# A change to a kernel

A Trainium2 kernel in Tile for eight cores. Each change is traced through the code before it is run; then its result is given, and at the end why.

## The inputs

From the reference program:

~~~python
kernel_name = 'mk_seq_postln_d1_jaxref_r4_c9b5e2'
~~~

The reference program's inputs, by name, type and shape, before any split over the cores:

~~~text
L0_attn_x: bfloat16 [8, 2048, 256]
L0_attn_Wq: bfloat16 [256, 256]
L0_attn_bq: bfloat16 [256]
L0_attn_Wk: bfloat16 [256, 256]
L0_attn_bk: bfloat16 [256]
L0_attn_Wv: bfloat16 [256, 256]
L0_attn_bv: bfloat16 [256]
L0_attn_Wo: bfloat16 [256, 256]
L0_attn_bo: bfloat16 [256]
L0_attn_rw: bfloat16 [16, 16, 64]
L0_ffn_Wg: bfloat16 [256, 1024]
L0_ffn_bg: bfloat16 [1024]
L0_ffn_Wu: bfloat16 [256, 1024]
L0_ffn_bu: bfloat16 [1024]
L0_ffn_Wd: bfloat16 [1024, 256]
L0_ffn_bd: bfloat16 [256]
L0_ffn_Wq: bfloat16 [256, 512]
L0_ffn_keys: bfloat16 [4, 64, 2, 64]
L0_ffn_down_embed: bfloat16 [1024, 256]
L0_ffn_up_embed: bfloat16 [1024, 256]
~~~

## The kernel

This version passes the check below.

~~~python
import concourse.bass as bass
import concourse.tile as tile
from concourse import mybir
from concourse.masks import make_identity
F32 = mybir.dt.float32
BF16 = mybir.dt.bfloat16
I32 = mybir.dt.int32
ALU = mybir.AluOpType
ACTF = mybir.ActivationFunctionType
AX = mybir.AxisListType
def input_shard_spec():
    return {"L0_attn_x": (("core_a", "core_b", "hbm"), None, None)}
def kernel(tc: tile.TileContext, ins: dict, outs: list) -> None:
    nc = tc.nc
    out = outs[0][:]
    x_in = ins["L0_attn_x"][:]
    A = lambda n: ins["L0_attn_" + n][:]
    Fi = lambda n: ins["L0_ffn_" + n][:]
    V, S, P, T = nc.vector, nc.scalar, nc.gpsimd, nc.tensor
    EPS = 1e-6
    LNEPS = 1e-5
    from contextlib import ExitStack
    with ExitStack() as st:
        pool = lambda name, bufs: st.enter_context(tc.sbuf_pool(name=name, bufs=bufs))
        psum = lambda name, bufs: st.enter_context(tc.psum_pool(name=name, bufs=bufs))
        cp = pool("const", 1)
        px = pool("px", 3)
        p2 = pool("p2", 2)
        pa_st = ExitStack()
        pa = pa_st.enter_context(tc.sbuf_pool(name="pa", bufs=1))
        pa3 = pa_st.enter_context(tc.sbuf_pool(name="pa3", bufs=3))
        ps_mm = psum("ps_mm", 4)
        ps_y = psum("ps_y", 1)
        ps_sm = psum("ps_sm", 2)
        ps_g = psum("ps_g", 1)
        MM = lambda: ps_mm.tile([128, 512], F32, name="mm", tag="mm")
        SM = lambda shape, dt, name: ps_sm.tile(shape, dt, name=name, tag="sm")
        Y2 = lambda: ps_y.tile([128, 512], F32, name="yy2", tag="yy2")
        warm = cp.tile([128, 1], F32, name="warm")
        P.memset(warm[:], 0.0)
        warm2 = cp.tile([128, 1], F32, name="warm2")
        S.activation(out=warm2[:], in_=warm[:], func=ACTF.Silu)
        wz = cp.tile([128, 128], BF16, name="wz")
        V.memset(wz[:], 0.0)
        wp_ = ps_y.tile([128, 512], F32, name="yy2", tag="yy2")
        for _ in range(22):
            T.matmul(wp_[:, 0:128], wz[:], wz[:], start=True, stop=True)
        x_sb = pa.tile([128, 16, 256], BF16, name="x_sb")
        xv = x_in[0].rearrange("(p t) d -> p t d", t=16)
        wk = cp.tile([128, 2, 256], BF16, name="wk")
        wv = cp.tile([128, 2, 256], BF16, name="wv")
        wq = cp.tile([128, 2, 256], BF16, name="wq")
        wo = cp.tile([128, 2, 256], BF16, name="wo")
        rwl = pa.tile([128, 2, 64], BF16, name="rwl")
        brow = cp.tile([128, 2, 256], BF16, name="brow")
        bcol_in = pa.tile([32, 128], BF16, name="bcol_in")
        bk_in = pa.tile([2, 128], BF16, name="bk_in")
        wg = cp.tile([128, 2, 1024], BF16, name="wg")
        wu = cp.tile([128, 2, 1024], BF16, name="wu")
        de = cp.tile([128, 8, 256], BF16, name="de")
        ue = cp.tile([128, 8, 256], BF16, name="ue")
        wd = cp.tile([128, 8, 256], BF16, name="wd")
        wfq = pa.tile([128, 2, 4, 2, 64], BF16, name="wfq")
        keys = pa.tile([128, 2, 128], BF16, name="keys")
        ident = cp.tile([128, 128], BF16, name="ident")
        make_identity(nc, ident[:])
        bvb = pa.tile([128, 256], BF16, name="bvb")
        cen = cp.tile([128, 2, 256], BF16, name="cen")
        P.memset(cen[:], -1.0 / 256)
        for dc in range(2):
            V.tensor_tensor(out=cen[:, dc, dc * 128:dc * 128 + 128], in0=cen[:, dc, dc * 128:dc * 128 + 128],
                            in1=ident[:], op=ALU.add)
        V.memset(brow[:], 0.0)
        w2 = lambda a: a.rearrange("(c p) e -> p c e", p=128)
        vec = lambda a: a.rearrange("(c p) -> c p", p=128)
        ld = nc.sync.dma_start
        ld2 = nc.scalar.dma_start
        ld(out=x_sb[:, 0:4, :], in_=xv[:, 0:4, :])
        ld2(out=wk[:], in_=w2(A("Wk")))
        ld(out=bk_in[:], in_=vec(A("bk")))
        ld2(out=bcol_in[16:18, :], in_=vec(A("bq")))
        ld(out=x_sb[:, 4:8, :], in_=xv[:, 4:8, :])
        ld2(out=rwl[:], in_=A("rw").rearrange("(c h) e f -> (h e) c f", c=2))
        ld(out=wv[:], in_=w2(A("Wv")))
        ld2(out=bcol_in[0:8, :], in_=vec(Fi("bg")))
        ld2(out=bcol_in[8:16, :], in_=vec(Fi("bu")))
        ld(out=x_sb[:, 8:12, :], in_=xv[:, 8:12, :])
        ld(out=wq[:], in_=w2(A("Wq")))
        ld(out=x_sb[:, 12:16, :], in_=xv[:, 12:16, :])
        ld(out=bvb[:], in_=A("bv").partition_broadcast(128))
        ld(out=wo[:], in_=w2(A("Wo")))
        ld(out=brow[0:1, 0, :], in_=A("bo").unsqueeze(0))
        ld(out=brow[0:1, 1, :], in_=Fi("bd").unsqueeze(0))
        ld(out=keys[:], in_=w2(Fi("keys").rearrange("h k p n -> (h k) (p n)")))
        for dc in range(2):
            src = Fi("Wq")[dc * 128:(dc + 1) * 128, :].rearrange("d (p h n) -> d p h n", p=2, h=4)
            for pp in range(2):
                ld(out=wfq[:, dc, :, pp, :], in_=src[:, pp])
        ld(out=de[:], in_=w2(Fi("down_embed")))
        ld(out=wg[:], in_=w2(Fi("Wg")))
        ld(out=wu[:], in_=w2(Fi("Wu")))
        ld(out=wd[:], in_=w2(Fi("Wd")))
        ld(out=ue[:], in_=w2(Fi("up_embed")))
        hm_i = cp.tile([128, 8], I32, name="hm_i")
        P.iota(hm_i[:], [[-16, 8]], base=0, channel_multiplier=1)
        hm1 = cp.tile([128, 8], BF16, name="hm1")
        hm = cp.tile([128, 8], BF16, name="hm")
        V.tensor_scalar(out=hm1[:], in0=hm_i[:], scalar1=0.0, scalar2=None, op0=ALU.is_ge)
        V.scalar_tensor_tensor(out=hm[:], in0=hm_i[:], scalar=15.0, in1=hm1[:], op0=ALU.is_le, op1=ALU.mult)
        rwb = cp.tile([128, 2, 8, 64], BF16, name="rwb")
        rwf = rwb[:].rearrange("p c h f -> p c (h f)")
        ones0 = cp.tile([128, 128], BF16, name="ones0")
        P.memset(ones0[:], 0.0)
        P.memset(ones0[0:1, :], 1.0)
        epsc = cp.tile([128, 128], BF16, name="epsc")
        P.memset(epsc[:], EPS)
        kvm = cp.tile([128, 8, 34], BF16, name="kvm")
        P.memset(kvm[:], 0.0)
        P.memset(kvm[0:64, :, 0:16], 1.0)
        P.memset(kvm[0:64, :, 32:33], 1.0)
        P.memset(kvm[64:128, :, 16:32], 1.0)
        P.memset(kvm[64:128, :, 33:34], 1.0)
        kio = cp.tile([128, 512], I32, name="kio")
        P.iota(kio[:], [[0, 8], [1, 64]], base=0, channel_multiplier=0)
        iotaJ = cp.tile([128, 128, 2], BF16, name="iotaJ")
        P.iota(iotaJ[:], [[1, 128], [0, 2]], base=0, channel_multiplier=0, allow_small_or_imprecise_dtypes=True)
        mhalf = cp.tile([128, 4], F32, name="mhalf")
        P.memset(mhalf[:], -0.5)
        iota8 = cp.tile([128, 8, 32], BF16, name="iota8")
        P.iota(iota8[:], [[1, 8], [0, 32]], base=0, channel_multiplier=0, allow_small_or_imprecise_dtypes=True)
        tokm = cp.tile([128, 4, 32], BF16, name="tokm")
        P.memset(tokm[:], 0.0)
        for q in range(4):
            P.memset(tokm[32 * q:32 * q + 32, q, :], 1.0)
        BG = lambda c: bcol[:, c:c + 1]
        BU = lambda c: bcol[:, 8 + c:9 + c]
        BQ = lambda m: bcol[:, 16 + m:17 + m]
        BK = lambda m: bkcol[:, m:m + 1]
        fold = pa.tile([128, 8, 128], F32, name="fold")
        def centre(w, n):
            h = 128
            P.tensor_tensor(out=fold[:, 0:n, 0:h], in0=w[:, :, 0:h], in1=w[:, :, h:2 * h], op=ALU.add)
            while h > 1:
                h //= 2
                P.tensor_tensor(out=fold[:, 0:n, 0:h], in0=fold[:, 0:n, 0:h], in1=fold[:, 0:n, h:2 * h], op=ALU.add)
            P.tensor_scalar(out=fold[:, 0:n, 0:1], in0=fold[:, 0:n, 0:1], scalar1=-1.0 / 256, scalar2=None, op0=ALU.mult)
            P.tensor_tensor(out=w[:], in0=w[:], in1=fold[:, 0:n, 0:1].to_broadcast([128, n, 256]), op=ALU.add)
        centre(wo, 2)
        centre(brow, 2)
        centre(wd, 8)
        centre(ue, 8)
        xT = cp.tile([128, 2, 2048], BF16, name="xT")
        vext = pa.tile([128, 16, 8, 34], BF16, name="vext")
        P.memset(vext[:, :, :, 32:34], 1.0)
        bcol = cp.tile([128, 18], F32, name="bcol")
        bkcol = cp.tile([128, 2], F32, name="bkcol")
        kvm2 = cp.tile([128, 8, 34], BF16, name="kvm2")
        P.memset(kvm2[:, :, 32:34], 0.0)
        epsn = cp.tile([128, 8, 2], BF16, name="epsn")
        P.memset(epsn[:], 1.0 / 128)
        kvx = ps_g.tile([128, 8, 34], F32, name="kvx", tag="g")
        deT = cp.tile([128, 2, 1024], BF16, name="deT")
        keyT = cp.tile([128, 2, 128], BF16, name="keyT")
        wfqT = cp.tile([128, 4, 256], BF16, name="wfqT")
        wsim = cp.tile([128, 2, 512], BF16, name="wsim")
        kvb = cp.tile([128, 8, 34], BF16, name="kvb")
        dp = st.enter_context(tc.tile_pool(name="land", bufs=1, space=bass.MemoryType.DRAM))
        every = [dp.tile([8, 128, 1024], BF16, name="every0"), dp.tile([8, 128, 512], BF16, name="every1")]
        lastland = [cp.tile([128, 8, 256], BF16, name="ll%d" % t) for t in range(4)]
        ET = mybir.EngineType
        qTs, qps = {}, {}
        def q_chunks(b, PS=None, dve=()):
            bs = slice(b * 512, b * 512 + 512)
            def qT_piece(m):
                if m == 0:
                    qTs[b] = p2.tile([128, 2, 512], BF16, name="qT")
                    qps[b] = p2.tile([128, 8, 512], BF16, name="qp")
                pp = (PS or MM)()
                for dc in range(2):
                    T.matmul(pp[:], wq[:, dc, m * 128:m * 128 + 128], xT[:, dc, bs], start=dc == 0, stop=dc == 1)
                S.activation(out=qTs[b][:, m, :], in_=pp[:], func=ACTF.Identity, bias=BQ(m), scale=1.0)
            def qp_piece(pr):
                m, r = pr // 4, pr % 4
                pp = (PS or MM)()
                T.matmul(pp[:], rwf[:, m, r * 128:r * 128 + 128], qTs[b][:, m, :], start=True, stop=True)
                if pr in dve:
                    V.tensor_scalar(out=qps[b][:, pr, :], in0=pp[:], scalar1=0.0, scalar2=None, op0=ALU.max)
                else:
                    S.activation(out=qps[b][:, pr, :], in_=pp[:], func=ACTF.Relu)
            return [lambda m=m: qT_piece(m) for m in range(2)] + [lambda p=p: qp_piece(p) for p in range(8)]
        def x_transpose(b):
            bs = slice(b * 512, b * 512 + 512)
            tp = SM([128, 2, 512], BF16, "tp")
            for t in range(4):
                for dc in range(2):
                    T.transpose(tp[:, dc, t * 128:t * 128 + 128], x_sb[:, 4 * b + t, dc * 128:dc * 128 + 128], ident[:])
            if b == 0:
                for dc in range(2):
                    V.tensor_copy(out=xT[:, dc, bs], in_=tp[:, dc])
            else:
                S.copy(out=xT[:, :, bs], in_=tp[:])
        kTs = {}
        def k_proj(b, m):
            bs = slice(b * 512, b * 512 + 512)
            if m == 0:
                kTs[b] = pa.tile([128, 2, 512], BF16, name="kT%d" % (b % 2))
            pp = MM()
            for dc in range(2):
                T.matmul(pp[:], wk[:, dc, m * 128:m * 128 + 128], xT[:, dc, bs], start=dc == 0, stop=dc == 1)
            S.activation(out=kTs[b][:, m, :], in_=pp[:], func=ACTF.Identity, bias=BK(m), scale=1.0)
        def v_pair(tt0):
            vp = Y2()
            for u in range(2):
                for dc in range(2):
                    T.matmul(vp[:, u * 256:u * 256 + 256], xT[:, dc, (tt0 + u) * 128:(tt0 + u) * 128 + 128], wv[:, dc, :],
                             start=dc == 0, stop=dc == 1)
            S.activation(out=vext[:, tt0:tt0 + 2, :, 0:32].rearrange("p t a b -> p (t a) b"),
                         in_=vp[:].rearrange("p (a b) -> p a b", b=32), func=ACTF.Copy)
        kpts = {}
        def k_feat(tt):
            b, t = tt // 4, tt % 4
            kpts[tt] = pa3.tile([128, 2, 4, 128], BF16, name="kpt")
            for m in range(2):
                pp = MM()
                T.matmul(pp[:], kTs[b][:, m, t * 128:t * 128 + 128], rwf[:, m, :], start=True, stop=True)
                V.tensor_scalar(out=kpts[tt][:, m].rearrange("p r f -> p (r f)"), in0=pp[:], scalar1=0.0, scalar2=EPS,
                                op0=ALU.max, op1=ALU.add)
        def kv_acc(tt):
            for pr in range(8):
                T.matmul(kvx[:, pr, :], kpts[tt][:, pr // 4, pr % 4, :], vext[:, tt, pr, :],
                         start=(tt == 0 and pr == 0), stop=tt == 15, skip_group_check=True)
        def wsim_part(dc, pp):
            wp = MM()
            for h in range(4):
                T.matmul(wp[:, h * 64:h * 64 + 64], wfqT[pp * 64:pp * 64 + 64, h, dc * 128:dc * 128 + 128],
                         keyT[pp * 64:pp * 64 + 64, h // 2, (h % 2) * 64:(h % 2) * 64 + 64], start=True, stop=True)
            (V.tensor_copy if dc else S.copy)(out=wsim[:, dc, pp * 256:pp * 256 + 256], in_=wp[:, 0:256])
        def deT_part(dc, half):
            tp = ps_mm.tile([128, 4, 128], BF16, name="tp2", tag="mm")
            for c in range(4):
                T.transpose(tp[:, c, :], de[:, half * 4 + c, dc * 128:dc * 128 + 128], ident[:])
            V.tensor_copy(out=deT[:, dc, half * 512:half * 512 + 512], in_=tp[:].rearrange("p a b -> p (a b)"))
        with tc.manual_schedule(engines={ET.PE, ET.Activation, ET.DVE}):
            x_transpose(0)
            bct = SM([128, 32], BF16, "bct")
            T.transpose(bct[:, 0:2], bk_in[:], ident[0:2, 0:2])
            V.tensor_copy(out=bkcol[:], in_=bct[:, 0:2])
            k_proj(0, 0)
            k_proj(0, 1)
            for c in range(2):
                V.tensor_tensor(out=rwb[:, c], in0=rwl[:, c].unsqueeze(1).to_broadcast([128, 8, 64]),
                                in1=hm[:].unsqueeze(2).to_broadcast([128, 8, 64]), op=ALU.mult)
            q0 = q_chunks(0, lambda: SM([128, 512], F32, "qps"))
            for tt in range(16):
                b = tt // 4
                if tt % 2 == 0:
                    v_pair(tt)
                if b < 3:
                    if tt % 4 == 1:
                        x_transpose(b + 1)
                    elif tt % 4 == 2:
                        k_proj(b + 1, 0)
                    elif tt % 4 == 3:
                        k_proj(b + 1, 1)
                    elif tt == 4:
                        bct = SM([128, 32], BF16, "bct")
                        T.transpose(bct[:, 0:18], bcol_in[0:18, :], ident[0:18, 0:18])
                        V.tensor_copy(out=bcol[:], in_=bct[:, 0:18])
                        q0.pop(0)()
                    elif tt == 8:
                        q0.pop(0)()
                else:
                    q0.pop(0)()
                k_feat(tt)
                if b == 3:
                    q0.pop(0)()
                if tt >= 2:
                    kv_acc(tt - 2)
            V.tensor_tensor(out=kvm2[:, :, 0:32], in0=bvb[:].rearrange("p (a b) -> p a b", b=32), in1=kvm[:, :, 0:32],
                            op=ALU.mult)
            kv_acc(14)
            tp = SM([128, 2, 128], BF16, "tp3")
            for c in range(2):
                T.transpose(tp[:, c, :], keys[:, c, :], ident[:])
            S.copy(out=keyT[:], in_=tp[:])
            kv_acc(15)
            t1 = pa.tile([128, 8, 34], F32, name="t1")
            V.tensor_tensor(out=t1[:], in0=kvm2[:], in1=kvx[:, :, 32:33].to_broadcast([128, 8, 34]), op=ALU.mult)
            kvf = pa.tile([128, 8, 34], F32, name="kvf")
            V.tensor_tensor(out=kvf[:], in0=kvx[:], in1=kvm[:], op=ALU.mult)
            V.tensor_tensor(out=kvb[:], in0=kvf[:], in1=t1[:], op=ALU.add)
            tp = SM([128, 4, 256], BF16, "tp4")
            for h in range(4):
                for dc in range(2):
                    T.transpose(tp[:, h, dc * 128:dc * 128 + 128], wfq[:, dc, h].rearrange("d p n -> d (p n)"), ident[:])
            S.copy(out=wfqT[:], in_=tp[:])
        pa_st.close()
        p3 = st.enter_context(tc.sbuf_pool(name="p3", bufs=3, reuse_waits="tile"))
        p4 = st.enter_context(tc.sbuf_pool(name="p4", bufs=4, reuse_waits="tile"))
        p5 = st.enter_context(tc.sbuf_pool(name="p5", bufs=2, reuse_waits="tile"))
        def ln_stats(yp):
            sq = p3.tile([128, 256], BF16, name="sq")
            ss = p3.tile([128, 1], F32, name="ss")
            S.activation(out=sq[:], in_=yp, func=ACTF.Square, accum_out=ss[:])
            rs = p3.tile([128, 1], F32, name="rs")
            P.tensor_scalar(out=rs[:], in0=ss[:], scalar1=1.0 / 256, scalar2=LNEPS, op0=ALU.mult, op1=ALU.add)
            P.tensor_tensor(out=rs[:], in0=rs[:], in1=mhalf[:, 0:1], op=ALU.pow)
            return rs[:]
        def ln_pair(b, ts):
            B = blk[b]
            mv = p3.tile([128, 2, 2], F32, name="mvp")
            for i, t in enumerate(ts):
                bst = p3.tile([128, 6], F32, name="bst")
                V.bn_stats(out=bst[:], in_=B.yp[t])
                V.bn_aggr(out=mv[:, i, :], in_=bst[:])
            rs = p3.tile([128, 2], F32, name="rsp")
            P.tensor_scalar(out=rs[:], in0=mv[:, :, 1], scalar1=LNEPS, scalar2=None, op0=ALU.add)
            P.tensor_tensor(out=rs[:], in0=rs[:], in1=mhalf[:, 0:2], op=ALU.pow)
            for i, t in enumerate(ts):
                B.ln[t] = rs[:, i:i + 1]
        class Blk:
            pass
        blk = [Blk() for _ in range(4)]
        def A1p(b, t):
            B = blk[b]
            if t == 0:
                B.ob = p2.tile([128, 4, 256], BF16, name="obf")
                B.oT = p2.tile([128, 2, 512], BF16, name="oT")
                B.x1 = p2.tile([128, 4, 256], BF16, name="x1")
                B.x1T = px.tile([128, 2, 512], BF16, name="x1T")
                B.tv = p2.tile([128, 2, 16, 8], F32, name="tv")
                B.yp, B.ln, B.at, B.sp = {}, {}, {}, {}
            qp = qps[b]
            if b == 0 and t >= 2:
                at = ps_mm.tile([128, 8, 34], F32, name="atm", tag="mm")
            else:
                at = SM([128, 8, 34], F32, "at")
            T.matmul(at[:], epsc[:], kvb[:], start=True, stop=False, skip_group_check=True)
            T.matmul(at[:, :, 32:34], epsc[:], epsn[:], start=False, stop=False, skip_group_check=True)
            for pr in range(8):
                T.matmul(at[:, pr, :], qp[:, pr, t * 128:t * 128 + 128], kvb[:, pr, :], start=False, stop=pr == 7,
                         skip_group_check=True)
            B.at[t] = at
        def A1v(b, t):
            B = blk[b]
            at = B.at[t]
            rn = p3.tile([128, 8, 2], F32, name="rn")
            V.reciprocal(out=rn[:], in_=at[:, :, 32:34])
            V.tensor_tensor(out=B.ob[:, t, :].rearrange("p (a h d) -> p a h d", a=8, h=2),
                            in0=at[:, :, 0:32].rearrange("p a (h d) -> p a h d", h=2),
                            in1=rn[:].unsqueeze(3).to_broadcast([128, 8, 2, 16]), op=ALU.mult)
        def A2(b, t):
            B = blk[b]
            tp = SM([128, 2, 128], BF16, "tpo")
            for dc in range(2):
                T.transpose(tp[:, dc, :], B.ob[:, t, dc * 128:dc * 128 + 128], ident[:])
            S.copy(out=B.oT[:, :, t * 128:t * 128 + 128], in_=tp[:])
        def A3p(b, t):
            B = blk[b]
            gs = slice(b * 512 + t * 128, b * 512 + t * 128 + 128)
            GB = lambda: ps_g.tile([128, 512], F32, name="gb", tag="g")
            YS = lambda: SM([128, 512], F32, "ys")
            yp = (MM if b else (Y2, GB, YS, YS)[t])()[:, 0:256]
            T.matmul(yp, ones0[:], brow[:, 0, :], start=True, stop=False)
            for dc in range(2):
                T.matmul(yp, xT[:, dc, gs], cen[:, dc, :], start=False, stop=False)
            for dc in range(2):
                T.matmul(yp, B.oT[:, dc, t * 128:t * 128 + 128], wo[:, dc, :], start=False, stop=dc == 1)
            B.yp[t] = yp
        def A3v(b, t):
            blk[b].ln[t] = ln_stats(blk[b].yp[t])
        def A3b(b, t):
            B = blk[b]
            rs = B.ln[t]
            S.activation(out=B.x1[:, t, :], in_=B.yp[t], func=ACTF.Copy, scale=rs)
        def A4(b, t):
            B = blk[b]
            if b == 0:
                tp = ps_mm.tile([128, 2, 128], BF16, name="tpm", tag="mm")
            else:
                tp = SM([128, 2, 128], BF16, "tpo")
            for dc in range(2):
                T.transpose(tp[:, dc, :], B.x1[:, t, dc * 128:dc * 128 + 128], ident[:])
            (V.tensor_copy if b == 1 else S.copy)(out=B.x1T[:, :, t * 128:t * 128 + 128], in_=tp[:])
        def A5p(b, t):
            B = blk[b]
            sp = SM([128, 512], F32, "sim")
            for dc in range(2):
                T.matmul(sp[:], B.x1T[:, dc, t * 128:t * 128 + 128], wsim[:, dc, :], start=dc == 0, stop=dc == 1)
            B.sp[t] = sp
        def A5v(b, t):
            B = blk[b]
            sp = B.sp[t]
            pk = p5.tile([128, 512], I32, name="pk")
            V.scalar_tensor_tensor(out=pk[:], in0=sp[:].bitcast(I32), scalar=-64, in1=kio[:],
                                   op0=ALU.bitwise_and, op1=ALU.bitwise_or)
            pkf = pk[:].bitcast(F32)
            for pp in range(2):
                for h in range(4):
                    V.max(out=B.tv[:, pp, t * 4 + h, :], in_=pkf[:, (pp * 4 + h) * 64:(pp * 4 + h) * 64 + 64])
        def A1(b, t):
            A1p(b, t)
            A1v(b, t)
        def A3(b, t):
            A3p(b, t)
            A3v(b, t)
        def A5(b, t):
            A5p(b, t)
            A5v(b, t)
        SEGS = [(0, 1, 8, 0), (1, 2, 4, 8), (2, 4, 2, 12), (4, 8, 1, 16)]
        def K1(b):
            B = blk[b]
            tv = B.tv
            ti = p2.tile([128, 2, 16, 8], I32, name="ti")
            V.tensor_scalar(out=ti[:], in0=tv[:].bitcast(I32), scalar1=63, scalar2=None, op0=ALU.bitwise_and)
            tx = p2.tile([128, 16, 8], I32, name="tx")
            V.tensor_scalar(out=tx[:], in0=ti[:, 0], scalar1=64, scalar2=1023, op0=ALU.mult, op1=ALU.min)
            B.cv = p2.tile([128, 16, 20], F32, name="cv")
            B.cj = p2.tile([128, 16, 20], I32, name="cj")
            for (a0, a1, nb, off) in SEGS:
                na = a1 - a0
                shp = [128, 16, na, nb]
                P.tensor_tensor(out=B.cv[:, :, off:off + na * nb].rearrange("p g (a b) -> p g a b", a=na),
                                in0=tv[:, 0, :, a0:a1].unsqueeze(3).to_broadcast(shp),
                                in1=tv[:, 1, :, 0:nb].unsqueeze(2).to_broadcast(shp), op=ALU.add)
                V.tensor_tensor(out=B.cj[:, :, off:off + na * nb].rearrange("p g (a b) -> p g a b", a=na),
                                in0=tx[:, :, a0:a1].unsqueeze(3).to_broadcast(shp),
                                in1=ti[:, 1, :, 0:nb].unsqueeze(2).to_broadcast(shp), op=ALU.bitwise_or)
        def K2(b):
            B = blk[b]
            cpk = p2.tile([128, 16, 20], I32, name="cpk")
            V.scalar_tensor_tensor(out=cpk[:], in0=B.cv[:].bitcast(I32), scalar=-1024, in1=B.cj[:],
                                   op0=ALU.bitwise_and, op1=ALU.bitwise_or)
            B.sel = p2.tile([128, 16, 8], F32, name="sel")
            for g in range(16):
                V.max(out=B.sel[:, g, :], in_=cpk[:, g, :].bitcast(F32))
            B.df = p2.tile([128, 16, 8], F32, name="df")
            V.tensor_tensor(out=B.df[:], in0=B.sel[:], in1=B.sel[:, :, 0:1].to_broadcast([128, 16, 8]), op=ALU.subtract)
        def K3(b):
            B = blk[b]
            si = B.sel[:].rearrange("p a b -> p (a b)").bitcast(I32)
            li = p2.tile([128, 128], I32, name="li")
            V.tensor_scalar(out=li[:], in0=si, scalar1=127, scalar2=None, op0=ALU.bitwise_and)
            hi = p2.tile([128, 128], I32, name="hi")
            V.tensor_scalar(out=hi[:], in0=si, scalar1=7, scalar2=7, op0=ALU.logical_shift_right, op1=ALU.bitwise_and)
            lb = p2.tile([128, 128], BF16, name="lb")
            P.tensor_copy(out=lb[:], in_=li[:])
            hb = p2.tile([128, 128], BF16, name="hb")
            P.tensor_copy(out=hb[:], in_=hi[:])
            B.lb, B.hb = lb, hb
        def K4(b):
            B = blk[b]
            lb, hb = B.lb, B.hb
            B.lT = p2.tile([128, 4, 32], BF16, name="lT")
            hT = p2.tile([128, 4, 32], BF16, name="hT")
            V.transpose(B.lT[:].rearrange("p a b -> p (a b)"), lb[:])
            V.transpose(hT[:].rearrange("p a b -> p (a b)"), hb[:])
            sm = p2.tile([128, 16], F32, name="smx")
            V.tensor_reduce(out=sm[:], in_=B.ex[:], axis=AX.X, op=ALU.add)
            rc = p2.tile([128, 16], F32, name="rc")
            V.reciprocal(out=rc[:], in_=sm[:])
            pb = p2.tile([128, 16, 8], BF16, name="pb")
            V.tensor_tensor(out=pb[:], in0=B.ex[:], in1=rc[:].unsqueeze(2).to_broadcast([128, 16, 8]), op=ALU.mult)
            pT = p2.tile([128, 4, 32], BF16, name="pT")
            V.transpose(pT[:].rearrange("p a b -> p (a b)"), pb[:].rearrange("p a b -> p (a b)"))
            B.X = p2.tile([128, 4, 8, 32], BF16, name="X")
            V.tensor_tensor(out=B.X[:], in0=hT[:].unsqueeze(2).to_broadcast([128, 4, 8, 32]),
                            in1=iota8[:].unsqueeze(1).to_broadcast([128, 4, 8, 32]), op=ALU.is_equal)
            B.pm = p2.tile([128, 4, 4, 32], BF16, name="pm")
            P.tensor_tensor(out=B.pm[:], in0=pT[:].unsqueeze(2).to_broadcast([128, 4, 4, 32]),
                            in1=tokm[:].unsqueeze(1).to_broadcast([128, 4, 4, 32]), op=ALU.mult)
            B.Y, B.XP = {}, {}
        def onehot(b, s):
            B = blk[b]
            t, hh = s // 2, s % 2
            free = {5: "wg", 6: "wu", 7: "deT"}
            if b == 3 and s in free:
                Y = cp.tile([128, 8, 128, 2], BF16, name=free[s])
            else:
                Y = p4.tile([128, 8, 128, 2], BF16, name="Y")
            lv = B.lT[:, t, hh * 16:hh * 16 + 16].rearrange("p (a b) -> p a b", b=2).unsqueeze(2)
            V.tensor_tensor(out=Y[:], in0=lv.to_broadcast([128, 8, 128, 2]),
                            in1=iotaJ[:].unsqueeze(1).to_broadcast([128, 8, 128, 2]), op=ALU.is_equal)
            B.Y[s] = Y
        def xprod(b, s):
            B = blk[b]
            t, hh = s // 2, s % 2
            if hh == 0:
                B.XP[t] = p3.tile([128, 8, 4, 32], BF16, name="XP")
            cs = slice(4 * hh, 4 * hh + 4)
            (V if hh and (b < 3 or t < 2) else P).tensor_tensor(out=B.XP[t][:, cs], in0=B.X[:, t, cs].unsqueeze(2).to_broadcast([128, 4, 4, 32]),
                            in1=B.pm[:, t].unsqueeze(1).to_broadcast([128, 4, 4, 32]), op=ALU.mult)
        def guz_gu(b, c):
            B = blk[b]
            if c == 0:
                B.hid = p2.tile([128, 8, 512], BF16, name="hid")
                B.Sz = p2.tile([128, 8, 512], BF16, name="Sz")
                B.ot = p2.tile([128, 4, 256], BF16, name="ot")
                B.y2, B.ln2, B.Pt, B.G = {}, {}, {}, {}
            cs_ = slice(c * 128, c * 128 + 128)
            x1T = B.x1T
            gp = MM()
            for dc in range(2):
                T.matmul(gp[:], wg[:, dc, cs_], x1T[:, dc, :], start=dc == 0, stop=dc == 1)
            sg = p3.tile([128, 512], BF16, name="sg")
            S.activation(out=sg[:], in_=gp[:], func=ACTF.Silu, bias=BG(c), scale=1.0)
            up = MM()
            for dc in range(2):
                T.matmul(up[:], wu[:, dc, cs_], x1T[:, dc, :], start=dc == 0, stop=dc == 1)
            us = p3.tile([128, 512], BF16, name="us")
            S.activation(out=us[:], in_=up[:], func=ACTF.Identity, bias=BU(c), scale=1.0)
            P.tensor_tensor(out=B.hid[:, c, :], in0=us[:], in1=sg[:], op=ALU.mult)
        def guz_z(b, c):
            B = blk[b]
            zp = MM()
            for dc in range(2):
                T.matmul(zp[:], deT[:, dc, c * 128:c * 128 + 128], B.x1T[:, dc, :], start=dc == 0, stop=dc == 1)
            S.activation(out=B.Sz[:, c, :], in_=zp[:], func=ACTF.Silu)
        def Gp(b, s):
            B = blk[b]
            t, hh = s // 2, s % 2
            if hh == 0:
                B.Pt[t] = p2.tile([128, 8, 4, 2, 16], BF16, name="Pt")
            if b < 3 or s == 0:
                G = ps_g.tile([128, 8, 4, 16], F32, name="G", tag="g")
            else:
                G = ps_mm.tile([128, 8, 4, 16], F32, name="G", tag="mm")
            for i in range(16):
                T.matmul(G[:, :, :, i], B.Y[s][:, i // 2, :, i % 2], B.XP[t][:, :, :, hh * 16 + i], start=True, stop=True)
            B.G[s] = G
            if b >= 2:
                B.G[s] = p5.tile([128, 8, 4, 16], BF16, name="gs")
                S.copy(out=B.G[s][:], in_=G[:])
        def Gv(b, s):
            B = blk[b]
            t, hh = s // 2, s % 2
            Szv = B.Sz[:].rearrange("p c (t q h s) -> p c t q h s", t=4, q=4, h=2)
            V.tensor_tensor(out=B.Pt[t][:, :, :, hh, :], in0=B.G[s][:], in1=Szv[:, :, t, :, hh, :], op=ALU.mult)
        def y2_mlp(b, t):
            B = blk[b]
            ts = slice(t * 128, t * 128 + 128)
            YS = lambda: SM([128, 512], F32, "ys")
            yp = (YS if b == 3 and t != 1 else Y2)()[:, 0:256]
            T.matmul(yp, ones0[:], brow[:, 1, :], start=True, stop=False)
            for dc in range(2):
                T.matmul(yp[:, dc * 128:dc * 128 + 128], B.x1T[:, dc, ts], ident[:], start=False, stop=False)
            for c in range(8):
                T.matmul(yp, B.hid[:, c, ts], wd[:, c, :], start=False, stop=False)
            B.y2[t] = yp
        def y2_exp(b, t):
            B = blk[b]
            yp = B.y2[t]
            for c in range(8):
                T.matmul(yp, B.Pt[t][:, c].rearrange("p q h s -> p (q h s)"), ue[:, c, :], start=False, stop=c == 7)
        def y2_v(b, t):
            blk[b].ln2[t] = ln_stats(blk[b].y2[t])
        def ln2_apply(b, t):
            B = blk[b]
            rs = B.ln2[t]
            S.activation(out=B.ot[:, t, :], in_=B.y2[t], func=ACTF.Copy, scale=rs)
        grp = [list(range(8))]
        cch = []
        outr = out.rearrange("r (p t) d -> r p t d", t=16)
        outp = out.rearrange("r (p t) d -> p r t d", t=16)
        lands = []
        def send(cc, i, land, b, t0, t1):
            ot = blk[b].ot[:, t0:t1, :].rearrange("p t d -> p (t d)")
            T0, T1 = 4 * b + t0, 4 * b + t1
            in_dram = any(land is e for e in every)
            if in_dram:
                land = land[:]
            inc = cc.remote_dma_broadcast_einops(land, ot, remote_sem=cc.sems[i],
                                                 repeat="R p f -> S R p f" if in_dram else "R p f -> S p R f")
            cc.wait_inc(cc.sems[i], inc, acquire=[land])
            if in_dram:
                ld(out=outr[:, :, T0:T1, :].rearrange("r p t d -> r p (t d)"), in_=land)
            else:
                ld(out=outp[:, :, T0:T1, :].rearrange("p r t d -> p r (t d)"), in_=land)
        def send_first():
            with tc.collective(replica_groups=grp, shared_outs=[every[0][:]], sems=1) as cc:
                send(cc, 0, every[0], 0, 0, 4)
        def open_sends():
            lands.extend([cp.tile([128, 8, 512], BF16, name="xT"), p2.tile([128, 8, 512], BF16, name="qp"),
                          p2.tile([128, 2, 8, 256], BF16, name="qp")])
            cm = tc.collective(replica_groups=grp, shared_outs=[e[:] for e in every[1:] + lands + lastland], sems=9)
            cch.append((cm, cm.__enter__()))
        def send_tile(t):
            send(cch[0][1], 4 + t, lastland[t][:], 3, t, t + 1)
        def expk(b):
            B = blk[b]
            B.ex = p2.tile([128, 16, 8], F32, name="ex")
            S.activation(out=B.ex[:], in_=B.df[:], func=ACTF.Exp)
        with tc.manual_schedule(engines={ET.PE, ET.Activation, ET.DVE, ET.Pool}):
            q1 = q_chunks(1, dve=range(8))
            nq = lambda: q1.pop(0)()
            for t in range(4):
                A1p(0, t)
            A1v(0, 0)
            A1v(0, 1)
            A2(0, 0)
            A1v(0, 2)
            A2(0, 1)
            A3p(0, 0)
            A1v(0, 3)
            A2(0, 2)
            A3p(0, 1)
            A2(0, 3)
            nq()
            A3p(0, 2)
            A3p(0, 3)
            ln_pair(0, (0, 1))
            ln_pair(0, (2, 3))
            A3b(0, 0)
            A3b(0, 1)
            nq()
            for i in range(2):
                wsim_part(0, i)
            A4(0, 0)
            A4(0, 1)
            nq()
            deT_part(0, 0)
            A3b(0, 2)
            A3b(0, 3)
            nq()
            for i in range(2):
                wsim_part(1, i)
            A4(0, 2)
            A4(0, 3)
            nq()
            deT_part(1, 0)
            nq()
            for p in range(-1, 3):
                qn = q_chunks(p + 3, dve=()) if p + 3 < 4 else []
                a = p + 2 if p < 2 else None
                for k in range(8):
                    t, hh = k // 2, k % 2
                    def qpop():
                        for _ in range(2 if k >= 6 else 1):
                            if qn:
                                qn.pop(0)()
                    inA = lambda i: a is not None and 0 <= i < 4
                    if p == 1 and k == 7:
                        open_sends()
                    if p >= 0:
                        Gp(p, k)
                    if k < 4:
                        A5p(p + 1, k)
                    if p < 0 and k == 0:
                        guz_gu(0, 0)
                        for _ in range(2):
                            nq()
                        guz_z(0, 0)
                        for _ in range(2):
                            nq()
                    if inA(k):
                        A1p(a, k)
                    if p < 0 and 1 <= k < 3:
                        deT_part(k - 1, 1)
                    if hh == 0:
                        if t > 0 and p >= 0:
                            y2_v(p, t - 1)
                        elif t == 0 and p > 0:
                            y2_v(p - 1, 3)
                    if inA(k - 3):
                        A3v(a, k - 3)
                    if inA(k - 4):
                        A4(a, k - 4)
                    if p >= 0 or k > 0:
                        guz_gu(p + 1, k)
                    if k == 5:
                        expk(p + 1)
                    if inA(k - 1):
                        A2(a, k - 1)
                    if inA(k - 3):
                        A3b(a, k - 3)
                    if p >= 0 and hh == 1:
                        y2_mlp(p, t)
                    if p >= 0 or k > 0:
                        guz_z(p + 1, k)
                    qpop()
                    if p >= 0 and k == 0:
                        Gv(p, k)
                    if inA(k):
                        A1v(a, k)
                    if p >= 0 and k > 0:
                        Gv(p, k)
                    if k < 4:
                        A5v(p + 1, k)
                    if inA(k - 2):
                        A3p(a, k - 2)
                    if p >= 0 and hh == 1:
                        y2_exp(p, t)
                    if k == 3:
                        K1(p + 1)
                    elif k == 4:
                        K2(p + 1)
                        K3(p + 1)
                    elif k == 6:
                        K4(p + 1)
                    if p >= 0 and k < 6:
                        xprod(p, k + 2)
                        onehot(p, k + 2)
                    elif k >= 6:
                        xprod(p + 1, k - 6)
                        onehot(p + 1, k - 6)
                    if hh == 0:
                        if t > 0 and p >= 0:
                            ln2_apply(p, t - 1)
                        elif t == 0 and p > 0:
                            ln2_apply(p - 1, 3)
                    elif k == 1 and p == 1:
                        send_first()
                    elif k == 1 and p == 2:
                        send(cch[0][1], 0, lands[0][:], 1, 0, 2)
                        send(cch[0][1], 1, every[1], 1, 2, 4)
                    elif k == 5 and p == 2:
                        send(cch[0][1], 2, lands[1][:], 2, 0, 2)
                    elif k == 7 and p == 2:
                        send(cch[0][1], 3, lands[2][:, 0], 2, 2, 3)
            def one(s):
                if s < 8:
                    onehot(3, s)
            def two(t):
                xprod(3, 2 * t)
                xprod(3, 2 * t + 1)
            xprod(3, 2)
            Gp(3, 0)
            Gp(3, 1)
            y2_v(2, 3)
            one(2)
            xprod(3, 3)
            Gv(3, 0)
            y2_mlp(3, 0)
            Gp(3, 2)
            Gv(3, 1)
            one(3)
            ln2_apply(2, 3)
            send(cch[0][1], 8, lands[2][:, 1], 2, 3, 4)
            two(2)
            two(3)
            one(4)
            Gv(3, 2)
            y2_mlp(3, 1)
            y2_exp(3, 0)
            Gp(3, 3)
            one(5)
            Gv(3, 3)
            Gp(3, 4)
            y2_v(3, 0)
            y2_mlp(3, 2)
            one(6)
            Gv(3, 4)
            ln2_apply(3, 0)
            send_tile(0)
            y2_exp(3, 1)
            Gp(3, 5)
            one(7)
            Gv(3, 5)
            y2_v(3, 1)
            ln2_apply(3, 1)
            send_tile(1)
            y2_mlp(3, 3)
            Gp(3, 6)
            Gv(3, 6)
            Gp(3, 7)
            Gv(3, 7)
            y2_exp(3, 2)
            y2_v(3, 2)
            ln2_apply(3, 2)
            send_tile(2)
            y2_exp(3, 3)
            y2_v(3, 3)
            ln2_apply(3, 3)
            send_tile(3)
            cch[0][0].__exit__(None, None, None)
~~~

## The check

Each version is built for the chip and then run in the instruction-level simulator with its race detector on. The run must end, and the outputs must be finite and agree with the reference within bounds. A version can fail by a data race, a semaphore race, a deadlock, NaN or inf, wrong values, a read of memory that it has not written, or a refusal by the build. The simulator fills memory that was never written with NaN and refuses most reads of bytes that still belong to an earlier tile. Tile gives a tile its slot at its first write; tiles of one tag take their slots in the order in which the code first writes them, while other ready work may be reordered; a deadlock over slots is found when the kernel is built.

## Change 1, to the kernel above

~~~diff
--- before.py
+++ after.py
@@ -630,7 +630,7 @@
             deT_part(1, 0)
             nq()
             for p in range(-1, 3):
-                qn = q_chunks(p + 3, dve=()) if p + 3 < 4 else []
+                qn = q_chunks(p + 3, dve=(2, 3, 5, 7) if p < 0 else ()) if p + 3 < 4 else []
                 a = p + 2 if p < 2 else None
                 for k in range(8):
                     t, hh = k // 2, k % 2
@@ -638,6 +638,14 @@
                         for _ in range(2 if k >= 6 else 1):
                             if qn:
                                 qn.pop(0)()
+                    def kst():
+                        if k == 3:
+                            K1(p + 1)
+                        elif k == 4:
+                            K2(p + 1)
+                            K3(p + 1)
+                        elif k == 6:
+                            K4(p + 1)
                     inA = lambda i: a is not None and 0 <= i < 4
                     if p == 1 and k == 7:
                         open_sends()
@@ -677,6 +685,8 @@
                         y2_mlp(p, t)
                     if p >= 0 or k > 0:
                         guz_z(p + 1, k)
+                    if p < 0 and k >= 4:
+                        kst()
                     qpop()
                     if p >= 0 and k == 0:
                         Gv(p, k)
@@ -690,13 +700,8 @@
                         A3p(a, k - 2)
                     if p >= 0 and hh == 1:
                         y2_exp(p, t)
-                    if k == 3:
-                        K1(p + 1)
-                    elif k == 4:
-                        K2(p + 1)
-                        K3(p + 1)
-                    elif k == 6:
-                        K4(p + 1)
+                    if p >= 0 or k < 4:
+                        kst()
                     if p >= 0 and k < 6:
                         xprod(p, k + 2)
                         onehot(p, k + 2)
~~~

### Trace

1. The diff by hunk.
 - Hunk 1: in trip p=-1, `q_chunks(2, ...)` gets `dve=(2, 3, 5, 7)`. Those pieces of `qps[2]` (tag `qp`, pool `p2`) leave PSUM tag `mm` through `V.tensor_scalar` instead of a ScalarE Relu. The other trips keep `dve=()`.
 - Hunk 2: defines `kst()`, which calls K1 at k=3, K2 and K3 at k=4, and K4 at k=6.
 - Hunk 3: for p<0 and k>=4, calls `kst()` between `guz_z` and `qpop`.
 - Hunk 4: the old place now calls it only for `p >= 0 or k < 4`.

2. Is each stage called exactly once per trip? With p=-1, K1 runs at k=3 through hunk 4 (3<4), and K2, K3 and K4 run at k=4 and k=6 through hunk 3. With p>=0 everything stays in the old place. `kst` reads `p` and `k` in the iteration that defines it, and neither has moved on by the call. The argument to the stage functions is `p + 1` as before.

3. Is the new vector instruction legal? `V.tensor_scalar(out=qps[b][:, pr, :], in0=pp[:], scalar1=0.0, scalar2=None, op0=ALU.max)` reads one fp32 [128,512] PSUM bank and writes bf16 to SBUF. It has one PSUM input and no PSUM write, so the PSUM page's limits on the Vector engine (at most one PSUM tensor input, 4-byte writes to PSUM) are kept. `max(x, 0)` rounded to bf16 equals the Relu it replaces, so values do not move.

4. Which piece falls where? The list of ten is two qT pieces and then qp 0 to 7. `qpop` takes one piece for k=0..5 and two for k=6,7, ten in all. So k=0 is qT0, k=1 qT1, k=2 qp0, k=3 qp1, k=4 qp2 (V), k=5 qp3 (V), k=6 qp4 (S) and qp5 (V), k=7 qp6 (S) and qp7 (V). Nothing is left in the list.

5. Are the producers of the moved stages ahead of them? K2(0) at k=4 reads `B.cv` and `B.cj`, both written by K1(0) at k=3. K3 reads `B.sel` from K2. `expk(0)` at k=5 reads `B.df` from K2 at k=4. K4 at k=6 reads `B.ex` from k=5 and `B.lb`, `B.hb` from k=4. `xprod(0,0)` and `onehot(0,0)` at k=6 come after K4 in the text and read `B.X`, `B.pm` and `B.lT`. All names exist when read, and Tile puts the semaphores on the data edges.

6. The queues of PE, ACT, DVE and Pool are fixed here, so a deadlock can come from PE waiting for a slot whose releasing vector instruction sits behind one that needs later PE work. Does such a place exist near the new V pieces? In k=1..3 it nearly does. PE issues `A5p(0,k)` and `A1p(1,k)`, which hold both `sm` slots, and then `A2(1,k-1)` needs one. That slot is freed only by `A1v` or `A5v`, which stand after `qpop` in the text. A vector piece popped there would sit ahead of `A1v` while its matmul sits behind `A2` on PE, which is a cycle.

7. That suspicion is tested against step 4. The pieces popped at k=0..3 are qT0, qT1, qp0 and qp1, and neither 0 nor 1 is in `(2, 3, 5, 7)`. So DVE at k=3 runs `A1v(1,3)`, `A5v(0,3)`, K1 as before. The first V piece is qp2 at k=4, where `inA(4)` is false and `A5v` needs k<4.

8. Trip k=4 by hand.
 - PE: A4(1,0) in `sm`, gp and up in `mm`, A2(1,3) in `sm`, zp, the qp2 matmul, A3p(1,2).
 - DVE: the A4(1,0) copy, K2, K3, the qp2 evacuation.
 - `sm`: the last three earlier tiles are sim(0,3), at(1,3) and tpo for A2(1,2). A4(1,0) takes the slot of at(1,3), freed by `A1v(1,3)` at k=3. A2(1,3) takes that of A2(1,2), freed by a ScalarE copy.
 - `mm`: the order is gp3, up3, zp3, qp1, yp1, gp4, up4, zp4, qp2, yp2 on four slots. gp4, up4 and zp4 take banks freed by ACT at k=3. qp2 takes one freed by ACT at k=4.
 - No PE wait here needs a vector instruction behind qp2.

9. Can K2 or K3, now ahead of the qp2 evacuation, hold DVE on something later? K2 waits on Pool's four `cv` adds from k=3. On Pool these follow `hid(0,3)`, fed by ACT from k=3 matmuls that precede qp2 on PE, and `A3v(1,0)`, whose yp is from k=2. K3's vector operations need only `sel`. Pool's `lb`, `hb` copies wait for DVE's `li`, `hi`, which now come earlier than before relative to the qp piece. `A3b(1,2)` at k=5 waits for Pool's `rs` behind those copies, and they finish without any k=5 work.

10. Trip k=5. DVE runs the A4(1,1) copy, then qp3. In `mm`, the banks that gp5, up5 and zp5 take are freed by ACT or, for qp2's, by V, ahead of any k=5 vector work. At the latest qp3 waits for yp2, freed by `A3b(1,2)`. On ACT that stands behind `expk(0)`, which needs `df` from K2 at k=4. DVE reaches K2 before qp3, so no ring forms.

11. Trips k=6 and k=7. At k=6 DVE runs the A4(1,2) copy, K4, qp5, `onehot(0,0)`. K4 needs ACT's `ex` from k=5 and Pool's `lb`, `hb`. The bank that qp5 takes is freed on ACT or by an earlier vector instruction. At k=7 DVE runs the A4(1,3) copy, qp7, `xprod(0,1)`, `onehot(0,1)`. qp7's matmul stands ahead of `Gp(0,0)` on PE, which needs `Y[0]` from k=6 and `XP[0]` from k=6 and k=7. PE therefore reaches qp7 without waiting for anything behind it on DVE.

12. Is the shared `qp` slot safe with two writers? `qps[2]` takes the slot of `qps[0]`, read last by `A1p(0,3)` on PE. Each V write waits for its own matmul, which PE issues after `A1p(0,3)`, and matmuls complete in program order, as the Trainium skill's tensor engine page states. ACT and V write different `pr` rows. `A1p(2,t)` in p=0 reads them after both writers by tracked edges. The later landing tile `lands[1]`, sharing the tag, waits for those PE readers, which are after all writers.

13. Slots of the moved stages: `cpk`, `sel`, `df`, `li`, `hi`, `lb`, `hb`, `lT`, `X`, `pm` and the rest are first-generation tiles of two-buffer tags, for b=0, so none waits for a slot. Their order within each tag stays 0, 1, 2, 3. No tile is added and no size changes.

14. Weighing: the riskiest new access is the vector evacuation of `mm` inside p=-1, because PE waits on later vector work in k=1..3. It closes on `dve=(2, 3, 5, 7)`, whose first piece is popped at k=4. No data, slot or value fault was found, so the forecast is a pass.

Verdict before the run: it passes the check (chance of passing: 93 in 100).

### Result

The version passed the check.

## Why change 1 passed

A near version deadlocked:

~~~text
concourse.bass_interp.DeadlockException: Deadlock detected!
Tile tpo_1096 (needed by I-1097, InstMatmult from kernel.py::356) is waiting for a slot of tag 'sm' of pool 'ps_sm' (bufs=2); all of that tag's slots are held by at_1068, sim_1065.
If the tiles on a line above must be live at the same time, raise bufs= for their tag or give some of them another tag.
Core 0, ins I-1098, InstMatmult from kernel.py::356 deadlocked waiting for instruction I-1097, InstMatmult from kernel.py::356 to start in instruction I-1098
Core 0, ins I-1099, InstTensorCopy from kernel.py::357 deadlocked waiting for instruction I-1098, InstMatmult from kernel.py::356 to complete in instruction I-1099
[cut]
~~~

From that version to this one:

~~~diff
--- before.py
+++ after.py
@@ -631,5 +631,5 @@
             nq()
             for p in range(-1, 3):
-                qn = q_chunks(p + 3, dve=(0, 2, 3, 5, 7) if p < 0 else ()) if p + 3 < 4 else []
+                qn = q_chunks(p + 3, dve=(2, 3, 5, 7) if p < 0 else ()) if p + 3 < 4 else []
                 a = p + 2 if p < 2 else None
                 for k in range(8):
~~~

The risky place is trip `p=-1` at `k=1` to `k=3`. There PE allocates `A5p(0,k)` and `A1p(1,k)`, filling both slots of tag `sm`, and then `A2(1,k-1)` needs a third tile. Only `A1v(1,k)` or `A5v(0,k)` frees one, and both stand on DVE behind `qpop()`. The rule comes from the code: PE and DVE keep their written order inside `manual_schedule`. So no vector evacuation may be popped there, because its matmul follows `A2` on PE.

`dve=(2, 3, 5, 7)` keeps to that. The pops at `k=0` to `k=3` are two `qT_piece` calls, then qp 0 and qp 1, all evacuated by ScalarE. The first vector piece comes at `k=4`, when `A5p` and `A1p` have stopped.

The near version adds 0 to the tuple, which puts a `V.tensor_scalar` at `k=2`. It waits for a matmul queued after `A2(1,1)`, while `A2(1,1)` waits for `A1v(1,2)` or `A5v(0,2)` queued after it. The message shows this shape: `tpo_1096` waits for `sm`, held by `at_1068` and `sim_1065`. The message gives no loop index, but the two versions differ only in the engine that evacuates the piece popped at `k=2`, so these are the tiles of that iteration.

On a chip. No chip run of this version is shown, and a pass in the simulator leaves that open.

The trace in hindsight. The forecast was right. Steps 4, 6 and 7 decided it: the pop table puts qp 0 at `k=2` and qp 2 at `k=4`, and step 6 described the ring that the near version then hit, on the same tag. Recounted, the pops are one each at `k=0` to `k=5` and two each at `k=6` and `k=7`, ten in all. The `mm` banks of steps 8, 10 and 11 close no ring on four slots. The pass settles the doubts of steps 8 to 11 about DVE being held by K2, K3, K4 or a bank. Step 8's naming of which earlier `sm` tile frees `A4(1,0)` is a guess about slot choice; either candidate is freed at `k=3`.

To carry over. When a PSUM evacuation moves to another engine under a fixed schedule, list in which iteration each piece is popped, and check that its matmul does not sit behind a PE instruction waiting for a slot that the same engine frees only later.
